# A change to a kernel

A Trainium2 kernel in raw Bass. Each change is traced through the code before it is run; then its result is given, and at the end why.

## The inputs

From the reference program:

~~~python
kernel_name = 'mk_macaron_d1_jaxref_r4_f4f024'
~~~

The reference program's inputs, by name, type and shape:

~~~text
L0_attn_x: float32 [4, 2048, 256]
L0_attn_ln1_w: float32 [256]
L0_attn_qw: float32 [256, 256]
L0_attn_kw: float32 [256, 256]
L0_attn_vw: float32 [256, 256]
L0_attn_bw: float32 [256, 8]
L0_attn_aw: float32 [256, 8]
L0_attn_A_log: float32 [8]
L0_attn_dt_bias: float32 [8]
L0_attn_gw: float32 [256, 256]
L0_attn_onorm_w: float32 [32]
L0_attn_ow: float32 [256, 256]
L0_attn_ln2_w: float32 [256]
L0_attn_fcw: float32 [256, 1024]
L0_attn_pw: float32 [1024, 256]
L0_ffn_router_w: float32 [8, 256]
L0_ffn_wg: float32 [8, 256, 1024]
L0_ffn_wu: float32 [8, 256, 1024]
L0_ffn_wd: float32 [8, 1024, 256]
~~~

## The kernel

This version passes the check below. Parts that the changes do not touch are left out, as marked.

~~~python
from contextlib import ExitStack
import concourse.bass as bass
import numpy as np
from concourse import mybir
from concourse.alu_op_type import AluOpType as ALU
ACT = mybir.ActivationFunctionType
AX = mybir.AxisListType
F32 = mybir.dt.float32
I32 = mybir.dt.int32
P = 128
B, T, D = 4, 2048, 256
N = B * T
TILES = N // P
KD = D // P
E, TOPK, CAP = 8, 2, max(1, int(1.25 * N / 8))
F = 1024
FB = F // P
H, HD = 8, 32
C = 32
NC = P // C
HG = 4
LEVELS = 5
SLOTS = E * CAP
SKIP = SLOTS
G_LEAST = -200.0
RES = 0.5
def constants():
    p = np.arange(P)
    same = (p[:, None] // C) == (p[None, :] // C)
# ... lines 30 to 44 left out
    at, where, parts = 0, {}, []
# ... lines 46 to 53 left out
    def __init__(self, meter, k, turn=0):
        self.meter, self.k, self.turn = meter, k, turn
class Meter:
    def __init__(self, sem, name, unit, each_turn):
        self.sem, self.name, self.unit, self.each_turn, self.k = sem, name, unit, each_turn, 0
        self.ahead = 0 if name.startswith("swdma") else 1
class Phase:
    def __init__(self, prog, name, turns=0):
        self.nc, self.book, self.name, self.turns = prog.nc, prog.book, name, turns
        self.semaphore = lambda n: prog.ctx.enter_context(prog.nc.semaphore(f"{name}_{n}"))
        self.loop = ExitStack()
        self.engines = {"pe": self.nc.tensor, "act": self.nc.scalar, "dve": self.nc.vector, "pool": self.nc.gpsimd, "sp": self.nc.sync}
        self.meters, self.waited, self.owners = {}, {}, {}
    def __enter__(self):
        for name, (unit, each_turn) in sorted(self.book.get((self.name, "meters"), {}).items()):
            m = self.meters[name] = Meter(self.semaphore(name), name, unit, each_turn)
            if self.turns and m.ahead:
                self.nc.sync.sem_inc(m.sem, unit * each_turn)
        self.passed = self.semaphore("passed")
        self.i = self.loop.enter_context(self.nc.Fori(0, self.turns)) if self.turns else 0
        return self
    def meter(self, name, unit):
        if name not in self.meters:
            self.meters[name] = Meter(self.semaphore(name), name, unit, 1)
        return self.meters[name]
    def wait(self, engine, *steps, plain=False):
# ... lines 80 to 86 left out
        for name, at in need.items():
            m = self.meters[name]
            self.waited[engine, name] = at
            self.engines[engine].wait_ge(m.sem, self.i * (m.unit * m.each_turn) + m.unit * at if self.turns else m.unit * at)
            if plain and self.turns:
                self.engines[engine].sem_inc(self.passed, 1)
    def run(self, engine, make, *steps, plain=False):
        self.wait(engine, *steps, plain=plain or engine == "pool")
        m = self.meter(engine, 1)
        m.k += 1
        make().then_inc(m.sem, 1)
        return Step(m, m.k)
    def dma(self, queue, buffer, make, *steps):
        self.wait(queue, *steps, plain=queue in ("pool", "sp"))
        m = self.meter(("swdma_" if queue == "pool" else "dma_") + buffer, 16)
        m.k += 1
        make().then_inc(m.sem, 16)
        return Step(m, m.k)
    def relay(self, engine, *steps):
        self.wait(engine, *steps, plain=engine in ("pool", "sp"))
        m = self.meter(engine, 1)
        m.k += 1
        self.engines[engine].sem_inc(m.sem, 1)
        return Step(m, m.k)
    def pe(self, make, *steps):
        return self.run("pe", make, *steps)
    def act(self, make, *steps):
        return self.run("act", make, *steps)
    def dve(self, make, *steps, plain=False):
        return self.run("dve", make, *steps, plain=plain)
    def pool(self, make, *steps):
        return self.run("pool", make, *steps)
    def release(self, buffer, *steps):
        self.owners[buffer] = steps
    def free(self, buffer):
        if buffer in self.owners or not self.turns:
            return self.owners.get(buffer, ())
        last = self.book.get((self.name, "owners"), {}).get(buffer, ())
        return tuple(Step(self.meters[name], k, -1) for name, k in last)
    def __exit__(self, *error):
# ... lines 127 to 131 left out
        for m in self.meters.values():
            if m.unit == 16:
                self.nc.sync.wait_ge(m.sem, 16 * m.k * (self.turns + m.ahead if self.turns else 1))
        self.nc.all_engine_barrier()
class Program:
    def __init__(self, nc, book, ctx, dram):
# ... lines 138 to 140 left out
        sb = self.sb
        self.bank = ctx.enter_context(nc.psum_tensor("bank", [P, 8, 512], F32))
# ... lines 143 to 146 left out
        self.router = sb("router", [P, KD, E])
# ... lines 148 to 152 left out
        self.logits = sb("logits", [P, E, TILES])
        self.slot = sb("slot", [P, TOPK, TILES], I32)
        self.fetch = sb("fetch", [P, TOPK, TILES], I32)
        self.weight = sb("weight", [P, TOPK, TILES])
    def sb(self, name, shape, dtype=F32):
        return self.ctx.enter_context(self.nc.sbuf_tensor(name, shape, dtype))
    def temp(self, stack, name, shape, dtype=F32):
        self.temps += 1
        return stack.enter_context(self.nc.sbuf_tensor(f"{name}_{self.temps}", shape, dtype))
    def c(self, name):
        at, width = self.where[name]
        return self.const[:, at:at + width]
    def rows(self, name, first, count):
        return self.dram[name][bass.ds(first, count), :].rearrange("(j p) d -> p j d", p=P)
    def start(self):
        nc, dram = self.nc, self.dram
        with Phase(self, "start") as ph, ExitStack() as tmp:
            zero = self.temp(tmp, "zero", [P, 8, D], F32)
            z = ph.dve(lambda: nc.vector.memset(zero[:, :, :], 0.0))
            for name in ("disp1", "disp2"):
                for n in range(SLOTS // (8 * P)):
                    ph.dma("act", "zero", lambda: nc.scalar.dma_start(self.rows(name, n * 8 * P, 8 * P), zero[:, :, :]), z)
            def load(dst, src, **how):
                return ph.dma("sp", "const", lambda: nc.sync.dma_start(dst, src, **how))
            blocks = lambda name: dram[name].rearrange("(k p) f -> p k f", p=P)
            load(self.const[:, :], dram["const"])
            load(self.level[:, :, :], dram["level"].rearrange("p (s i) -> p s i", s=LEVELS))
            load(self.router[:, :, :], blocks("router_t"))
            for w, a, b in ((self.w_qk, "qw", "kw"), (self.w_vg, "vw", "gw"), (self.w_ba, "bw", "aw")):
                half = w.shape[2] // 2
                load(w[:, :, 0:half], blocks(a))
                load(w[:, :, half:], blocks(b))
            load(self.w_o[:, :, :], blocks("ow"))
            load(self.w_fc[:, :, :], blocks("fcw"))
            load(self.w_p[:, :, :], blocks("pw"))
            load(self.ln1[:, :], dram["ln1_w"].rearrange("(k p) -> p k", p=P), allow_slow_non_contiguous=True)
            load(self.ln2[:, :], dram["ln2_w"].rearrange("(k p) -> p k", p=P), allow_slow_non_contiguous=True)
            load(self.onorm[:, :], dram["onorm_w"].partition_broadcast(P))
            load(self.decay[:, :], dram["A_log"].partition_broadcast(P))
            last = load(self.dt_bias[:, :], dram["dt_bias"].partition_broadcast(P))
            e = ph.act(lambda: nc.scalar.activation(self.decay[:, :], self.decay[:, :], ACT.Exp), last)
            ph.dve(lambda: nc.vector.tensor_scalar(self.decay[:, :], self.decay[:, :], -1.0, None, ALU.mult), e)
    def route_first(self):
        nc = self.nc
        J, U = 4, 2
        with ExitStack() as tmp:
            sb = lambda n, s: self.temp(tmp, n, s, F32)
            x4 = [sb(f"x4_{u}", [P, J, D]) for u in range(U)]
            xn = [sb(f"xn_{u}", [P, J, D]) for u in range(U)]
            xt = [sb(f"xt_{u}", [P, J, KD, P]) for u in range(U)]
            st = [sb(f"st_{u}", [P, J, 6]) for u in range(U)]
            mv = [sb(f"mv_{u}", [P, J, 2]) for u in range(U)]
            rs = [sb(f"rs_{u}", [P, J]) for u in range(U)]
            with Phase(self, "route1", TILES // (J * U)) as ph:
                for u in range(U):
                    row = ph.i * (J * U * P) + u * J * P
                    x = ph.dma("sp", f"x{u}", lambda: nc.sync.dma_start(x4[u][:, :, :], self.rows("x", row, J * P)), *ph.free(f"x4_{u}"))
                    for j in range(J):
                        s = ph.dve(lambda: nc.vector.bn_stats(st[u][:, j, :], x4[u][:, j, :]), x, *ph.free(f"st{u}"))
                    for j in range(J):
                        s = ph.dve(lambda: nc.vector.bn_aggr(mv[u][:, j, :], st[u][:, j, :]), s, *ph.free(f"mv{u}"), plain=True)
                    r = self.rsqrt(ph, rs[u][:, :], mv[u][:, :, 1], 1.0, 1e-5, s, *ph.free(f"mv{u}"))
                    ph.release(f"st{u}", s)
                    for j in range(J):
                        n = ph.dve(lambda: nc.vector.tensor_scalar(xn[u][:, j, :], x4[u][:, j, :], mv[u][:, j, 0:1], rs[u][:, j:j + 1],
                                                                   ALU.subtract, ALU.mult), r, *ph.free(f"xn{u}"))
                    ph.release(f"x4_{u}", n)
                    ph.release(f"mv{u}", n)
                    kept = ph.dma("sp", f"xn{u}", lambda: nc.sync.dma_start(self.rows("xn", row, J * P), xn[u][:, :, :]), n)
                    for j in range(J):
                        for k in range(KD):
                            o = self.bank[:, 2 * u + j // 2, (j % 2 * KD + k) * P:(j % 2 * KD + k + 1) * P]
                            t = ph.pe(lambda: nc.tensor.transpose(o, xn[u][:, j, k * P:(k + 1) * P], self.c("ident")), n, *ph.free(f"xt bank{u}"))
                    ph.release(f"xn{u}", kept, t)
                    for j in range(0, J, 2):
                        e = ph.act(lambda: nc.scalar.activation(xt[u][:, j:j + 2, :, :].rearrange("p j k t -> p (j k t)"), self.bank[:, 2 * u + j // 2, :], ACT.Copy),
                                   t, *ph.free(f"xt{u}"))
                    ph.release(f"xt bank{u}", e)
                    for j in range(J):
                        for k in range(KD):
                            m = ph.pe(lambda: nc.tensor.matmul(self.bank[:, 4 + u, j * E:(j + 1) * E], xt[u][:, j, k, :], self.router[:, k, :],
                                                               start=k == 0, stop=k == KD - 1), e, *ph.free(f"logit bank{u}"))
                    ph.release(f"xt{u}", m)
                    l = ph.dve(lambda: nc.vector.tensor_copy(self.logits[:, :, bass.ds(ph.i * (J * U) + u * J, J)],
                                                             self.bank[:, 4 + u, 0:J * E].rearrange("p (j e) -> p e j", e=E)), m, )
                    ph.release(f"logit bank{u}", l)
    def rsqrt(self, ph, out, in_, scale, eps, *steps):
        nc = self.nc
        a = ph.pool(lambda: nc.gpsimd.tensor_scalar(out, in_, scale, eps, ALU.mult, ALU.add), *steps)
        half = self.c("minus_half")[:, 0:out.free_size()]
        return ph.pool(lambda: nc.gpsimd.tensor_tensor(out, out, half, ALU.pow), a)
    def choose(self, name):
        nc, v, c = self.nc, self.nc.vector, self.c
        with ExitStack() as tmp:
# ... lines 247 to 260 left out
            with Phase(self, name) as ph:
                last = [()]
                def dve(make, *steps):
                    last[0] = (ph.dve(make, *last[0], *steps),)
                    return last[0][0]
                A = lambda t: t[:, :, :]
# ... lines 267 to 288 left out
                def total(src, out_bank, width, lhs="ones"):
                    x = last[0][0]
                    return ph.pe(lambda: nc.tensor.matmul(bank[out_bank][:, 0:width], c(lhs), src, start=True, stop=True), x)
# ... lines 292 to 306 left out
                def before(mask, out, tmp_):
                    total(flat(mask), 1, E * TILES, "before")
                    x = total(flat(mask), 2, E * TILES)
                    dve(lambda: v.tensor_copy(flat(tmp_), bank[2]), x)
                    dve(lambda: v.tensor_tensor_scan(flat(out), c("not_first_tile"), flat(tmp_), 0.0, ALU.mult, ALU.add))
                    dve(lambda: tt(A(out), A(out), A(tmp_), ALU.subtract))
                    dve(lambda: tt(A(out), A(out), psum(1), ALU.add), x)
# ... lines 314 to 350 left out
    def experts(self, name, disp, eo):
        nc, U, W = self.nc, 2, 256
        CH = CAP // W
        v = nc.vector
        with ExitStack() as tmp:
# ... lines 356 to 364 left out
            with Phase(self, name, E // U) as ph:
# ... lines 366 to 391 left out
                def load_rows(n):
                    par = n % 2
                    row = (ph.i * U + n // CH) * CAP + n % CH * W
                    return ph.dma("sp", f"d{par}", lambda: nc.sync.dma_start(d[par][:, :, :], self.rows(disp, row, W)), *ph.free(f"d{par}"))
                pending = None
                for n in range(U * CH):
# ... lines 398 to 410 left out
                    for r in range(FB // 2):
# ... lines 412 to 424 left out
                        out = act[par][:, 2 * r:2 * r + 2, :].rearrange("p f w -> p (f w)")
                        h = ph.act(lambda: nc.scalar.activation(th[q][:, :], gb, ACT.Tanh, scale=0.5), done["g"], *ph.free(f"th{q}"))
                        a = ph.dve(lambda: v.scalar_tensor_tensor(th[q][:, :], th[q][:, :], 1.0, gb, ALU.add, ALU.mult), h)
                        b = ph.dve(lambda: v.tensor_tensor(out, th[q][:, :], ub, ALU.mult), a, done["u"], *ph.free(f"act{par}"))
                        ph.release(f"g bank{q}", a)
                        ph.release(f"u bank{q}", b)
                        ph.release(f"th{q}", b)
                        acts.append(b)
                    ph.release(f"dT{par}", m)
# ... lines 434 to 437 left out
    def combine(self, ph, x, e, w, steps, out):
        v = self.nc.vector
        a = ph.dve(lambda: v.tensor_scalar(e[0], e[0], w[0], None, ALU.mult), *steps)
        a = ph.dve(lambda: v.scalar_tensor_tensor(e[0], e[1], w[1], e[0], ALU.mult, ALU.add), a)
        return ph.dve(lambda: v.scalar_tensor_tensor(out, e[0], RES, x, ALU.mult, ALU.add), a)
    def finish(self, eo):
        nc, U = self.nc, 4
        with ExitStack() as tmp:
            sb = lambda n, s, d=F32: self.temp(tmp, n, s, d)
            x = [sb(f"fx{u}", [P, D]) for u in range(U)]
# ... lines 448 to 450 left out
            wt = sb("fwt", [P, TOPK, U])
            with Phase(self, "finish", TILES // U) as ph:
                tile = ph.i * U
                a = ph.pool(lambda: nc.gpsimd.tensor_copy(at[:, :, :], self.fetch[:, :, bass.ds(tile, U)]), *ph.free("at"))
                w = ph.pool(lambda: nc.gpsimd.tensor_copy(wt[:, :, :], self.weight[:, :, bass.ds(tile, U)]), *ph.free("wt"))
                for u in range(U):
                    rows = self.dram["x2"][bass.ds((tile + u) * P, P), :]
                    xs = ph.dma("sp", f"x{u}", lambda: nc.sync.dma_start(x[u][:, :], rows), *ph.free(f"x{u}"))
                    g = [ph.dma("pool", f"e{u}", lambda: nc.gpsimd.indirect_dma_start(
                        out=e[u][k][:, :], out_offset=None, in_=self.dram[eo][:, :],
                        in_offset=bass.IndirectOffsetOnAxis(ap=at[:, k, u:u + 1], axis=0)), a, *ph.free(f"e{u}")) for k in range(TOPK)]
                    o = self.combine(ph, x[u][:, :], (e[u][0][:, :], e[u][1][:, :]), (wt[:, 0, u:u + 1], wt[:, 1, u:u + 1]),
                                     (xs, *g, w, *ph.free(f"y{u}")), y[u][:, :])
                    ph.release(f"x{u}", o)
                    ph.release(f"e{u}", o)
                    rows_out = self.dram["out"][bass.ds((tile + u) * P, P), :]
                    s = ph.dma("sp", f"y{u}", lambda: nc.sync.dma_start(rows_out, y[u][:, :]), o)
                    ph.release(f"y{u}", s)
                ph.release("at", o)
                ph.release("wt", o)
    def attention(self, eo):
        nc, v, g_, sc = self.nc, self.nc.vector, self.nc.gpsimd, self.nc.scalar
        c, bank = self.c, self.bank
        with ExitStack() as tmp:
            sb = lambda n, s, d=F32: self.temp(tmp, n, s, d)
            two = lambda n, s, d=F32: [sb(f"{n}{q}", s, d) for q in range(2)] * 2
            four = lambda n, s, d=F32: [sb(f"{n}{q}", s, d) for q in range(B)]
            one = lambda n, s, d=F32: [sb(n, s, d)] * B
            x_in, e0, e1 = (two(n, [P, D]) for n in ("x_in", "e0", "e1"))
            at, wt = two("at", [P, TOPK], I32), two("wt", [P, TOPK])
            x1, xa, gg = four("x1", [P, D]), four("xa", [P, D]), four("gg", [P, H, HD])
            nw, vb, kc = (four(n, [P, H, HD]) for n in ("nw", "vb", "kc"))
            gamma, qgT = four("gamma", [P, 3 * H]), four("qgT", [P, 2, P])
            st, mv, small, junk, th = ({z: sb(n + z, s) for z in "fb"} for n, s in
                                       (("st", [P, 6]), ("mv", [P, 2]), ("small", [P, 4]), ("junk", [P, D]), ("th", [P, 512])))
            h, hT, sq = one("h", [P, D]), one("hT", [P, KD, P]), one("sq", [P, 512])
            qk, vg = one("qk", [P, 2 * H, HD]), one("vg", [P, 2 * H, HD])
            tiny, ba = one("tiny", [P, 10, H]), one("ba", [P, 2 * H])
            rq, ro = one("rq", [P, 2 * H]), one("ro", [P, H])
            gv, gx, dc = one("gv", [P, H, HD]), one("gx", [P, H, HD]), one("dc", [P, H, HD])
            kb, qg = one("kb", [P, H, HD]), one("qg", [P, H, HD])
            dm, bq, kT = two("dm", [P, H, P]), two("bq", [P, 2, 2, P]), two("kT", [P, 2, P])
            NT, X, R = one("NT", [P, H, P]), one("X", [P, H, P]), one("R", [P, H, P])
            Y, Bt, WT = two("Y", [P, H, P]), two("Bt", [P, H, P]), one("WT", [P, 2, P])
            us, sm, os_, og, ogT = one("us", [P, H * HD]), one("sm", [P, 2, P]), one("os", [P, D]), one("og", [P, D]), one("ogT", [P, KD, P])
            x1a, h2, h2T, aT = one("x1a", [P, D]), one("h2", [P, D]), one("h2T", [P, KD, P]), one("aT", [P, FB, P])
            x2, xn2, xn2T = two("x2", [P, D]), two("xn2", [P, D]), one("xn2T", [P, KD, P])
            S = [sb(f"S{b}", [P, 2, P]) for b in range(B)]
            flat = lambda t: t[:, :, :].rearrange("p a b -> p (a b)")
            over_hd = lambda t: t.unsqueeze(2).to_broadcast([P, t.shape[1], HD])
            per4 = lambda m: m.unsqueeze(1).to_broadcast([P, HG, P])
            def stages(ph):
                row = lambda n: (ph.i + n // B) * P + n % B * T
                tile = lambda n: (ph.i + n // B) + n % B * (T // P)
                def norm(x, out, z, steps, free):
                    s = ph.dve(lambda: v.bn_stats(st[z][:, :], x), *steps, *ph.free(f"st{z}"))
                    s = ph.dve(lambda: v.bn_aggr(mv[z][:, :], st[z][:, :]), s, *ph.free(f"mv{z}"), plain=True)
                    ph.release(f"st{z}", s)
                    r = self.rsqrt(ph, small[z][:, 0:1], mv[z][:, 1:2], 1.0, 1e-5, s, *ph.free(f"small0{z}"))
                    n = ph.dve(lambda: v.tensor_scalar(out, x, mv[z][:, 0:1], small[z][:, 0:1], ALU.subtract, ALU.mult), r, *free)
                    ph.release(f"mv{z}", n)
                    ph.release(f"small0{z}", n)
                    return n
                def rms(x, out, z, steps, free):
                    a = ph.act(lambda: sc.activation(junk[z][:, :], x, ACT.Square, accum_out=small[z][:, 1:2]), *steps, *ph.free(f"junk{z}"), *ph.free(f"small1{z}"))
                    ph.release(f"junk{z}", a)
                    r = self.rsqrt(ph, small[z][:, 1:2], small[z][:, 1:2], 1.0 / D, 1e-6, a)
                    n = ph.dve(lambda: v.tensor_scalar(out, x, small[z][:, 1:2], None, ALU.mult), r, *free)
                    ph.release(f"small1{z}", n)
                    return n
                def transpose(x, out, no, name, steps, scale=None):
                    for k in range(KD):
                        t = ph.pe(lambda: nc.tensor.transpose(bank[:, no, k * P:(k + 1) * P], x[:, k * P:(k + 1) * P], c("ident")), *steps, *ph.free(f"bank{no}"))
                    if scale is None:
                        e = ph.act(lambda: sc.activation(flat(out), bank[:, no, 0:KD * P], ACT.Copy), t, *ph.free(name))
                    else:
                        for k in range(KD):
                            e = ph.act(lambda: sc.activation(out[:, k, :], bank[:, no, k * P:(k + 1) * P], ACT.Copy, scale=scale[:, k:k + 1]), t, *ph.free(name))
                    ph.release(f"bank{no}", e)
                    return t, e
                def fetch(n):
                    b, q = n % B, n % 2
                    ia = ph.pool(lambda: g_.tensor_copy(at[q][:, :], self.fetch[:, :, bass.ds(tile(n), 1)].rearrange("p k t -> p (k t)")), *ph.free(f"fetched{q}"))
                    iw = ph.pool(lambda: g_.tensor_copy(wt[q][:, :], self.weight[:, :, bass.ds(tile(n), 1)].rearrange("p k t -> p (k t)")), *ph.free(f"fetched{q}"))
                    xs = ph.dma("sp", f"x{q}", lambda: nc.sync.dma_start(x_in[q][:, :], self.dram["x"][bass.ds(row(n), P), :]), *ph.free(f"fetched{q}"))
                    for k, e in enumerate((e0[q], e1[q])):
                        got = ph.dma("pool", f"e{q}", lambda: g_.indirect_dma_start(
                            out=e[:, :], out_offset=None, in_=self.dram[eo][:, :],
                            in_offset=bass.IndirectOffsetOnAxis(ap=at[q][:, k:k + 1], axis=0)), ia, *ph.free(f"fetched{q}"))
                    yield 4
                    ph.release(f"fetch{b}", iw, ph.relay("sp", xs, got))
                def front(n):
                    b, q = n % B, n % 2
                    x = self.combine(ph, x_in[q][:, :], (e0[q][:, :], e1[q][:, :]), (wt[q][:, 0:1], wt[q][:, 1:2]),
                                     (*ph.free(f"fetch{b}"), *ph.free(f"x1{b}")), x1[b][:, :])
                    ph.release(f"fetched{q}", x)
                    yield 1.5
                    a = norm(x1[b][:, :], xa[b][:, :], "f", (x,), ph.free(f"xa{b}"))
                    yield 2.5
                    a = rms(xa[b][:, :], h[b][:, :], "f", (a,), ph.free("h"))
# ... lines 551 to 596 left out
                    bs = d(lambda: v.tensor_scalar(half_beta, beta, 0.5, None, ALU.mult), x)
                    pv = ph.pool(lambda: g_.tensor_tensor(gv[b][:, :, :], over_hd(g), c("within").unsqueeze(1).to_broadcast([P, H, HD]), ALU.mult), gs, *ph.free("gv"))
                    px = ph.pool(lambda: g_.tensor_copy(gx[b][:, :, :], over_hd(g)), gs, *ph.free("gx"))
                    yield 1.5
                    a = ph.act(lambda: sc.activation(sq[b][:, :], flat(qk[b]), ACT.Square), silu[0], *ph.free("sq"))
                    a = ph.dve(lambda: v.tensor_reduce(rq[b][:, :], sq[b][:, :].rearrange("p (h k) -> p h k", k=HD), AX.X, ALU.add), a, *ph.free("rq"))
                    ph.release("sq", a)
                    a = self.rsqrt(ph, rq[b][:, :], rq[b][:, :], 1.0, 4e-6, a)
# ... lines 605 to 607 left out
                    sums = bank[:, 3, 16:16 + 3 * H]
                    ph.pe(lambda: nc.tensor.matmul(sums[:, 0:H], c("upto"), g, start=True, stop=True), gs, *ph.free("bank3"))
                    ph.pe(lambda: nc.tensor.matmul(sums[:, H:2 * H], c("after"), g, start=True, stop=True), gs)
                    for k in range(2):
                        m = ph.pe(lambda: nc.tensor.matmul(sums[:, 2 * H + NC * k:2 * H + NC * (k + 1)], gx[b][:, HG * k:HG * (k + 1), :].rearrange("p a b -> p (a b)"),
                                                           c("chunk"), start=True, stop=True), px)
                    ms = ph.pe(lambda: nc.tensor.matmul(bank[:, 3, 128:128 + H * HD], c("after"), flat(gv[b]), start=True, stop=True), pv)
                    ph.release("gv", ms)
                    ph.release("gx", ms)
                    ga = ph.act(lambda: sc.activation(gamma[b][:, :], sums, ACT.Exp), ms, *ph.free(f"gamma{b}"))
                    gd = ph.act(lambda: sc.activation(flat(dc[b]), bank[:, 3, 128:128 + H * HD], ACT.Exp), ms, *ph.free("dc"))
                    ph.release("bank3", gd)
                    yield 2.5
                    dms = ph.pool(lambda: g_.tensor_tensor(dm[b][:, :, :].rearrange("p h (c i) -> p h c i", c=NC),
                                                           dc[b][:, :, :].unsqueeze(2).to_broadcast([P, H, NC, HD]),
                                                           c("causal").rearrange("p (c i) -> p c i", c=NC).unsqueeze(1).to_broadcast([P, H, NC, HD]), ALU.mult),
                                  gd, *ph.free(f"dm{q}"))
                    ph.release("dc", dms)
                    qn, kn, vv, gate = qk[b][:, 0:H, :], qk[b][:, H:, :], vg[b][:, 0:H, :], vg[b][:, H:, :]
                    down, up = gamma[b][:, 0:H], gamma[b][:, H:2 * H]
                    on = {"pool": (ph.pool, g_), "dve": (ph.dve, v)}
                    times = lambda engine, out, x, y, *s: on[engine][0](lambda: on[engine][1].tensor_tensor(out[:, :, :], x, over_hd(y), ALU.mult), *s)
                    skb = times("dve", kb[b], kn, beta, qkn, bs, *ph.free("kb"))
                    sqg = times("dve", qg[b], qn, down, qkn, ga, *ph.free("qg"))
                    yield 1.5
                    x = ph.dve(lambda: v.tensor_scalar(ng, down, -1.0, None, ALU.mult), ga)
                    snw = times("dve", nw[b], kb[b][:, :, :], ng, skb, x, *ph.free(f"nw{b}"))
                    skc = times("pool", kc[b], kn, up, qkn, ga, *ph.free(f"kc{b}"))
                    svb = times("pool", vb[b], vv, half_beta, silu[1], bs, *ph.free(f"vb{b}"))
                    ph.release("tiny", snw, ms, svb)
                    sgg = ph.pool(lambda: g_.tensor_tensor(gg[b][:, :, :], gate, self.onorm[:, :].unsqueeze(1).to_broadcast([P, H, HD]), ALU.mult), silu[1], *ph.free(f"gg{b}"))
                    ph.release("vg", sgg, svb)
                    yield 2
                    f2 = lambda t: t.rearrange("p h k -> p (h k)")
                    for k in range(2):
                        for m_, src in ((0, f2(kb[b][:, :, :])), (1, f2(qn))):
                            t0 = ph.pe(lambda: nc.tensor.transpose(bank[:, 2, (2 * k + m_) * P:(2 * k + m_ + 1) * P], src[:, k * P:(k + 1) * P], c("ident")),
                                       skb, qkn, *ph.free("bank2"))
                    x0 = ph.act(lambda: sc.activation(bq[b][:, :, :, :].rearrange("p a b t -> p (a b t)"), bank[:, 2, :], ACT.Copy), t0, *ph.free(f"bq{q}"))
                    ph.release("bank2", x0)
                    for k in range(2):
                        for m_, src in ((0, f2(kn)), (1, f2(qg[b][:, :, :]))):
                            t1 = ph.pe(lambda: nc.tensor.transpose(bank[:, 3, (2 * m_ + k) * P:(2 * m_ + k + 1) * P], src[:, k * P:(k + 1) * P], c("ident")),
                                       sqg, *ph.free("bank3"))
                    ph.release("kb", t0, snw)
                    ph.release("qg", t1)
                    ph.release("qk", t1, skc)
                    y1 = ph.dve(lambda: v.tensor_copy(flat(kT[b]), bank[:, 3, 0:2 * P]), t1, *ph.free(f"kT{q}"))
                    y2 = ph.dve(lambda: v.tensor_copy(flat(qgT[b]), bank[:, 3, 2 * P:4 * P]), t1, *ph.free(f"qgT{b}"))
                    ph.release("bank3", y2)
                    ph.release(f"front{b}", x0, y2, dms, snw, svb, skc, sgg, ga)
                    yield 2.5
                def solve(n):
                    b, q = n % B, n % 2
                    ready_in = ph.free(f"front{b}")
                    for k in range(2):
                        for r in range(HG):
                            gm = ph.pe(lambda: nc.tensor.matmul(bank[:, r, 2 * P * k:2 * P * (k + 1)], kT[b][HD * r:HD * (r + 1), k, :],
                                                                bq[b][HD * r:HD * (r + 1), k, :, :].rearrange("p a t -> p (a t)"), start=True, stop=True),
                                       *ready_in, *ph.free(f"bank{r}"))
                    ph.release(f"bq{q}", gm)
                    ph.release(f"kT{q}", gm)
                    nt = {}
                    for k in range(2):
                        heads = slice(HG * k, HG * (k + 1))
                        nt[k] = ph.dve(lambda: v.scalar_tensor_tensor(NT[b][:, heads, :], bank[:, 0:HG, 2 * P * k:2 * P * k + P], -1.0, dm[b][:, heads, :],
                                                                      ALU.mult, ALU.mult), gm, *ready_in, *ph.free("NT"))
                        bt = ph.dve(lambda: v.tensor_tensor(Bt[b][:, heads, :], bank[:, 0:HG, 2 * P * k + P:2 * P * (k + 1)], dm[b][:, heads, :], ALU.mult),
                                    gm, *ready_in, *ph.free(f"Bt{q}"))
                    for r in range(HG):
                        ph.release(f"bank{r}", bt)
                    ph.release(f"dm{q}", bt)
                    yield 6
                    ready = {}
                    for k in range(2):
                        heads = slice(HG * k, HG * (k + 1))
                        y = ph.pool(lambda: g_.tensor_copy(Y[b][:, heads, :], per4(c("ident"))), *ph.free(f"Y{q}"))
                        ready[k] = ph.dve(lambda: v.copy_predicated(Y[b][:, heads, :], per4(self.level[:, 0, :]), NT[b][:, heads, :]), y, nt[k], plain=True)
                    yield 1.5
                    f3 = lambda t: t.rearrange("p h k -> p (h k)")
                    got = {}
                    for s in range(1, LEVELS):
                        for k in range(2):
                            for r in range(HG):
                                t = ph.pe(lambda: nc.tensor.transpose(bank[:, k, r * P:(r + 1) * P], Y[b][:, HG * k + r, :], c("ident")), ready[k], *ph.free(f"bank{k}"))
                            got[k] = ph.act(lambda: sc.activation(f3(X[b][:, HG * k:HG * (k + 1), :]), bank[:, k, :], ACT.Copy), t, *ph.free(f"X{k}"))
                            yield 0.8
                        for k in range(2):
                            for r in range(HG):
                                m = ph.pe(lambda: nc.tensor.matmul(bank[:, k, r * P:(r + 1) * P], NT[b][:, HG * k + r, :], X[b][:, HG * k + r, :], start=True, stop=True), got[k])
                            ph.release(f"X{k}", m)
                            got[k] = ph.act(lambda: sc.activation(f3(R[b][:, HG * k:HG * (k + 1), :]), bank[:, k, :], ACT.Copy), m, *ph.free(f"R{k}"))
                            yield 1.2
                        for k in range(2):
                            for r in range(HG):
                                m = ph.pe(lambda: nc.tensor.matmul(bank[:, k, r * P:(r + 1) * P], R[b][:, HG * k + r, :], Y[b][:, HG * k + r, :], start=True, stop=True), got[k])
                            ph.release(f"R{k}", m)
                            ready[k] = ph.dve(lambda: v.copy_predicated(Y[b][:, HG * k:HG * (k + 1), :], per4(self.level[:, s, :]),
                                                                        bank[:, k, :].rearrange("p (r t) -> p r t", r=HG)), m, plain=True)
                            ph.release(f"bank{k}", ready[k])
                            yield 1.2
                    ph.release("NT", m)
                    ph.release(f"solve{b}", ready[1], bt)
                def back(n):
                    b, q = n % B, n % 2
                    got = (*ph.free(f"front{b}"), *ph.free(f"solve{b}"))
                    for k in range(2):
                        for r in range(HG):
                            m = ph.pe(lambda: nc.tensor.matmul(bank[HD * r:HD * (r + 1), 4, k * P:(k + 1) * P], nw[b][:, HG * k + r, :], Y[b][:, HG * k + r, :], start=True, stop=True),
                                      *got, *ph.free("bank4"))
                    ph.release(f"nw{b}", m)
                    w = ph.act(lambda: sc.activation(flat(WT[b]), bank[:, 4, 0:2 * P], ACT.Copy), m, *ph.free("WT"))
                    ph.release("bank4", w)
                    yield 2
                    for hd in range(H):
                        m = ph.pe(lambda: nc.tensor.matmul(bank[:, 5, hd * HD:(hd + 1) * HD], Y[b][:, hd, :], vb[b][:, hd, :], start=hd == 0, stop=False, skip_group_check=True),
                                  *got, *ph.free("bank5"))
                    ph.release(f"vb{b}", m)
                    ph.release(f"Y{q}", m)
                    yield 2
                    prev = ph.free(f"S{b}")
                    for ch in range(NC):
                        part = slice(C * ch, C * (ch + 1))
                        for k in range(2):
                            mu = ph.pe(lambda: nc.tensor.matmul(bank[part, 5, k * P:(k + 1) * P], WT[b][:, k, part], S[b][:, k, :], start=False, stop=True, skip_group_check=True),
                                       w, *prev)
                        u = ph.act(lambda: sc.activation(us[b][part, :], bank[part, 5, 0:D], ACT.Copy), mu, *ph.free("us"))
                        for k in range(2):
                            mo = ph.pe(lambda: nc.tensor.matmul(bank[part, 7, k * P:(k + 1) * P], qgT[b][:, k, part], S[b][:, k, :], start=k == 0, stop=False, skip_group_check=True),
                                       *prev, *ph.free("bank7"))
                        yield 1
                        for k in range(2):
                            ms = ph.pe(lambda: nc.tensor.matmul(bank[:, 6, k * P:(k + 1) * P], kc[b][part, HG * k:HG * (k + 1), :].rearrange("p a b -> p (a b)"),
                                                                us[b][part, k * P:(k + 1) * P], start=True, stop=True), u, *ph.free("bank6"))
                        x = ph.dve(lambda: v.tensor_tensor(sm[b][:, :, :], bank[:, 6, 0:2 * P].rearrange("p (n t) -> p n t", n=2),
# ... lines 743 to 754 left out
                    ph.release(f"gamma{b}", x)
                    ph.release("bank5", u)
                    for hd in range(H):
                        m = ph.pe(lambda: nc.tensor.matmul(bank[:, 7, hd * HD:(hd + 1) * HD], Bt[b][:, hd, :], us[b][:, hd * HD:(hd + 1) * HD], start=False, stop=True,
                                                           skip_group_check=True), u)
                    ph.release("us", m)
                    ph.release(f"Bt{q}", m)
                    o = bank[:, 7, 0:D]
                    a = ph.act(lambda: sc.activation(os_[b][:, :], o, ACT.Square), m, *ph.free("os"))
                    a = ph.dve(lambda: v.tensor_reduce(ro[b][:, :], os_[b][:, :].rearrange("p (h k) -> p h k", k=HD), AX.X, ALU.add), a, *ph.free("ro"))
                    ph.release("os", a)
                    a = self.rsqrt(ph, ro[b][:, :], ro[b][:, :], 1.0 / HD, 1e-6, a)
                    yield 4
                    o3 = og[b][:, :].rearrange("p (h k) -> p h k", k=HD)
                    a = ph.dve(lambda: v.tensor_tensor(o3, o.rearrange("p (h k) -> p h k", k=HD), over_hd(ro[b][:, :]), ALU.mult), a, *ph.free("og"))
                    ph.release("bank7", a)
                    ph.release("ro", a)
# ... lines 772 to 776 left out
                    for k in range(KD):
                        m = ph.pe(lambda: nc.tensor.matmul(bank[:, 5, 0:D], ogT[b][:, k, :], self.w_o[:, k, :], start=k == 0, stop=k == KD - 1), e, *ph.free("bank5"))
                    ph.release("ogT", m)
                    a = ph.dve(lambda: v.scalar_tensor_tensor(x1a[b][:, :], bank[:, 5, 0:D], RES * 0.5, xa[b][:, :], ALU.mult, ALU.add), m, *ph.free("x1a"))
                    ph.release("bank5", a)
                    ph.release(f"xa{b}", a)
                    yield 1.5
                    a = rms(x1a[b][:, :], h2[b][:, :], "b", (a,), ph.free("h2"))
                    yield 2
                    t, e = transpose(h2[b], h2T[b], 4, "h2T", (a,), self.ln2)
                    ph.release("h2", t)
                    yield 1.5
                    acts = []
                    for k2 in range(2):
                        for f in range(4):
                            for k in range(KD):
                                fb = 4 * k2 + f
                                m = ph.pe(lambda: nc.tensor.matmul(bank[:, 6 + k2, f * P:(f + 1) * P], self.w_fc[:, k, fb * P:(fb + 1) * P], h2T[b][:, k, :],
                                                                   start=k == 0, stop=k == KD - 1), e, *ph.free(f"bank{6 + k2}"))
                        a = ph.act(lambda: sc.activation(th["b"][:, :], bank[:, 6 + k2, :], ACT.Tanh, scale=0.5), m, *ph.free("thb"))
                        a = ph.dve(lambda: v.scalar_tensor_tensor(aT[b][:, 4 * k2:4 * k2 + 4, :].rearrange("p f t -> p (f t)"), th["b"][:, :], 1.0, bank[:, 6 + k2, :],
                                                                  ALU.add, ALU.mult), a, *ph.free("aT"))
                        ph.release("thb", a)
                        ph.release(f"bank{6 + k2}", a)
                        acts.append(a)
                        yield 2
                    ph.release("h2T", m)
                    for f in range(FB):
                        m = ph.pe(lambda: nc.tensor.matmul(bank[:, 5, 0:D], aT[b][:, f, :], self.w_p[:, f, :], start=f == 0, stop=f == FB - 1), acts[f // 4], *ph.free("bank5"))
                        if f == FB // 2 - 1:
                            yield 1
                    ph.release("aT", m)
                    a = ph.dve(lambda: v.scalar_tensor_tensor(x2[b][:, :], bank[:, 5, 0:D], RES * 0.5, x1a[b][:, :], ALU.mult, ALU.add), m, *ph.free(f"x2{q}"))
                    ph.release("bank5", a)
                    ph.release("x1a", a)
                    a = ph.dve(lambda: v.tensor_tensor(x2[b][:, :], x2[b][:, :], x1[b][:, :], ALU.add), a)
                    ph.release(f"x1{b}", a)
                    kept = ph.dma("sp", f"x2{q}", lambda: nc.sync.dma_start(self.dram["x2"][bass.ds(row(n), P), :], x2[b][:, :]), a)
                    yield 3
                    a = norm(x2[b][:, :], xn2[b][:, :], "b", (a,), ph.free(f"xn2{q}"))
                    ph.release(f"x2{q}", kept, a)
                    kept = ph.dma("sp", f"xn2{q}", lambda: nc.sync.dma_start(self.dram["xn"][bass.ds(row(n), P), :], xn2[b][:, :]), a)
                    yield 2.5
                    t, e = transpose(xn2[b], xn2T[b], 4, "xn2T", (a,))
                    ph.release(f"xn2{q}", kept, t)
                    yield 1
                    for k in range(KD):
                        m = ph.pe(lambda: nc.tensor.matmul(bank[:, 5, 0:E], xn2T[b][:, k, :], self.router[:, k, :], start=k == 0, stop=k == KD - 1), e, *ph.free("bank5"))
                    ph.release("xn2T", m)
                    a = ph.dve(lambda: v.tensor_copy(self.logits[:, :, bass.ds(tile(n), 1)].rearrange("p e t -> p (e t)"), bank[:, 5, 0:E]), m)
                    ph.release("bank5", a)
                return fetch, front, solve, back
            def together(*streams):
                live = [[0.0, k, s] for k, s in enumerate(streams)]
                while live:
                    one_ = min(live, key=lambda t: t[:2])
                    cost = next(one_[2], None)
                    if cost is None:
                        live.remove(one_)
                    else:
                        one_[0] += cost
            with Phase(self, "attention_first") as ph:
                fetch, front, solve, back = stages(ph)
                for b in range(B):
                    ph.dve(lambda: v.memset(S[b][:, :, :], 0.0))
                together(fetch(0))
                together(fetch(1), front(0))
                together(fetch(2), front(1), solve(0))
            with Phase(self, "attention", T // P) as ph:
                fetch, front, solve, back = stages(ph)
                for b in range(B):
                    together(back(b), solve(b + 1), front(b + 2), fetch(b + 3))
    def build(self):
        self.start()
        self.route_first()
        self.choose("choose1")
        self.scatter("scatter1", "disp1")
        self.experts("experts1", "disp1", "eo")
        self.attention("eo")
        self.choose("choose2")
        self.scatter("scatter2", "disp2")
        self.experts("experts2", "disp2", "eo2")
        self.finish("eo2")
DRAM_IN = {
    "x": (N, D), "ln1_w": (D,), "qw": (D, D), "kw": (D, D), "vw": (D, D), "bw": (D, H), "aw": (D, H), "A_log": (H,), "dt_bias": (H,),
    "gw": (D, D), "onorm_w": (HD,), "ow": (D, D), "ln2_w": (D,), "fcw": (D, F), "pw": (F, D),
    "router_t": (D, E), "wg": (E * D, F), "wu": (E * D, F), "wd": (E * F, D),
}
SCRATCH = {"xn": (N, D), "disp1": (SLOTS, D), "disp2": (SLOTS, D), "eo": (SLOTS, D), "eo2": (SLOTS, D), "x2": (N, D)}
def build(nc, book, parts=None):
    const, _, level = constants()
    dram = {n: nc.dram_tensor(f"in_{n}", s, F32, kind="ExternalInput").ap() for n, s in DRAM_IN.items()}
    dram["const"] = nc.dram_tensor("in_const", const.shape, F32, kind="ExternalInput").ap()
    dram["level"] = nc.dram_tensor("in_level", level.shape, I32, kind="ExternalInput").ap()
    for n, s in SCRATCH.items():
        dram[n] = nc.dram_tensor(f"tmp_{n}", s, F32, kind="Internal").ap()
    dram["out"] = nc.dram_tensor("out", (N, D), F32, kind="ExternalOutput").ap()
    with ExitStack() as ctx:
        p = Program(nc, book, ctx, dram)
        (parts or Program.build)(p)
    return nc
def layout(inputs):
    a = {n: np.ascontiguousarray(inputs["L0_attn_" + n]) for n in DRAM_IN if "L0_attn_" + n in inputs}
    a["x"] = a["x"].reshape(N, D)
    a["router_t"] = np.ascontiguousarray(np.transpose(inputs["L0_ffn_router_w"]))
    for n in ("wg", "wu", "wd"):
        w = np.ascontiguousarray(inputs["L0_ffn_" + n])
        a[n] = w.reshape(w.shape[0] * w.shape[1], w.shape[2])
    const, _, level = constants()
    a["const"], a["level"] = const, level
    return {f"in_{n}": x for n, x in a.items()}
def kernel(**inputs):
    import concourse.bacc as bacc
    from concourse.bass_utils import run_bass_kernel_spmd
    book = {}
    build(bacc.Bacc("TRN2", target_bir_lowering=False, num_devices=1), book)
    nc = build(bacc.Bacc("TRN2", target_bir_lowering=False, num_devices=1), book)
    r = run_bass_kernel_spmd(nc, [layout(inputs)], core_ids=[0])
    return r.results[0]["out"].reshape(B, T, D)
~~~

## The check

Each version is built for the chip and then run in the instruction-level simulator with its race detector on. The run must end, and the outputs must be finite and agree with the reference within bounds. A version can fail by a data race, a semaphore race, a deadlock, NaN or inf, wrong values, a read of memory that it has not written, or a refusal by the build. The simulator fills memory that was never written with NaN and refuses most reads of bytes that still belong to an earlier tile. The race detector takes semaphore waits and drains, with what follows from them, as order. Queue order serves between TensorE's matmuls and transposes, except in the row-tile case below; on another engine it does not order a compute instruction's write after an earlier compute instruction's read, whatever the distance. It also counts as data races, when nothing orders them, two engines on one PSUM bank and 32-partition quadrant, reads included; two matmuls from different row tiles of one tiling mode into one bank and quadrant; and two Pool instructions in which different Q7 cores both read or both write the same 16 partitions, the cores being counted from each operand's start partition. A wait on an engine's compute instruction covers its earlier compute instructions. Most reads of SBUF or PSUM bytes last written under another tensor's name are refused, padding included.

## Change 1, to the kernel above

~~~diff
--- before.py
+++ after.py
@@ -481,7 +481,7 @@
             x1, xa, gg = four("x1", [P, D]), four("xa", [P, D]), four("gg", [P, H, HD])
             nw, vb, kc = (four(n, [P, H, HD]) for n in ("nw", "vb", "kc"))
             gamma, qgT = four("gamma", [P, 3 * H]), four("qgT", [P, 2, P])
-            st, mv, small, junk, th = ({z: sb(n + z, s) for z in "fb"} for n, s in
+            st, mv, small, junk, th = ({z: sb(n + z, s) for z in "fbr"} for n, s in
                                        (("st", [P, 6]), ("mv", [P, 2]), ("small", [P, 4]), ("junk", [P, D]), ("th", [P, 512])))
             h, hT, sq = one("h", [P, D]), one("hT", [P, KD, P]), one("sq", [P, 512])
             qk, vg = one("qk", [P, 2 * H, HD]), one("vg", [P, 2 * H, HD])
@@ -660,24 +660,24 @@
                 def solve(n):
                     b, q = n % B, n % 2
                     ready_in = ph.free(f"front{b}")
+                    nt = {}
                     for k in range(2):
                         for r in range(HG):
-                            gm = ph.pe(lambda: nc.tensor.matmul(bank[:, r, 2 * P * k:2 * P * (k + 1)], kT[b][HD * r:HD * (r + 1), k, :],
+                            gm = ph.pe(lambda: nc.tensor.matmul(bank[:, 2 * k + r // 2, r % 2 * 2 * P:(r % 2 + 1) * 2 * P], kT[b][HD * r:HD * (r + 1), k, :],
                                                                 bq[b][HD * r:HD * (r + 1), k, :, :].rearrange("p a t -> p (a t)"), start=True, stop=True),
-                                       *ready_in, *ph.free(f"bank{r}"))
+                                       *ready_in, *ph.free(f"bank{2 * k + r // 2}"))
+                        heads = slice(HG * k, HG * (k + 1))
+                        gram = bank[:, 2 * k:2 * k + 2, :].rearrange("p n (r a t) -> p a (n r) t", r=2, a=2)
+                        nt[k] = ph.dve(lambda: v.scalar_tensor_tensor(NT[b][:, heads, :], gram[:, 0, :, :], -1.0, dm[b][:, heads, :],
+                                                                      ALU.mult, ALU.mult), gm, *ready_in, *ph.free("NT"))
+                        bt = ph.dve(lambda: v.tensor_tensor(Bt[b][:, heads, :], gram[:, 1, :, :], dm[b][:, heads, :], ALU.mult),
+                                    gm, *ready_in, *ph.free(f"Bt{q}"))
+                        ph.release(f"bank{2 * k}", bt)
+                        ph.release(f"bank{2 * k + 1}", bt)
+                        yield 2.5
                     ph.release(f"bq{q}", gm)
                     ph.release(f"kT{q}", gm)
-                    nt = {}
-                    for k in range(2):
-                        heads = slice(HG * k, HG * (k + 1))
-                        nt[k] = ph.dve(lambda: v.scalar_tensor_tensor(NT[b][:, heads, :], bank[:, 0:HG, 2 * P * k:2 * P * k + P], -1.0, dm[b][:, heads, :],
-                                                                      ALU.mult, ALU.mult), gm, *ready_in, *ph.free("NT"))
-                        bt = ph.dve(lambda: v.tensor_tensor(Bt[b][:, heads, :], bank[:, 0:HG, 2 * P * k + P:2 * P * (k + 1)], dm[b][:, heads, :], ALU.mult),
-                                    gm, *ready_in, *ph.free(f"Bt{q}"))
-                    for r in range(HG):
-                        ph.release(f"bank{r}", bt)
                     ph.release(f"dm{q}", bt)
-                    yield 6
                     ready = {}
                     for k in range(2):
                         heads = slice(HG * k, HG * (k + 1))
@@ -806,26 +806,32 @@
                         if f == FB // 2 - 1:
                             yield 1
                     ph.release("aT", m)
-                    a = ph.dve(lambda: v.scalar_tensor_tensor(x2[b][:, :], bank[:, 5, 0:D], RES * 0.5, x1a[b][:, :], ALU.mult, ALU.add), m, *ph.free(f"x2{q}"))
+                    a = ph.dve(lambda: v.scalar_tensor_tensor(x2[b][:, :], bank[:, 5, 0:D], RES * 0.5, x1a[b][:, :], ALU.mult, ALU.add), m,
+                               *ph.free(f"x2 read{q}"), *ph.free(f"x2 kept{q}"))
                     ph.release("bank5", a)
                     ph.release("x1a", a)
                     a = ph.dve(lambda: v.tensor_tensor(x2[b][:, :], x2[b][:, :], x1[b][:, :], ALU.add), a)
                     ph.release(f"x1{b}", a)
                     kept = ph.dma("sp", f"x2{q}", lambda: nc.sync.dma_start(self.dram["x2"][bass.ds(row(n), P), :], x2[b][:, :]), a)
+                    ph.release(f"to route{q}", a)
+                    ph.release(f"x2 kept{q}", kept)
                     yield 3
-                    a = norm(x2[b][:, :], xn2[b][:, :], "b", (a,), ph.free(f"xn2{q}"))
-                    ph.release(f"x2{q}", kept, a)
+                def route(n):
+                    b, q = n % B, n % 2
+                    a = norm(x2[b][:, :], xn2[b][:, :], "r", ph.free(f"to route{q}"), ph.free(f"xn2{q}"))
+                    ph.release(f"x2 read{q}", a)
                     kept = ph.dma("sp", f"xn2{q}", lambda: nc.sync.dma_start(self.dram["xn"][bass.ds(row(n), P), :], xn2[b][:, :]), a)
-                    yield 2.5
-                    t, e = transpose(xn2[b], xn2T[b], 4, "xn2T", (a,))
+                    yield 2
+                    t, e = transpose(xn2[b], xn2T[b], 6, "xn2T", (a,))
                     ph.release(f"xn2{q}", kept, t)
                     yield 1
                     for k in range(KD):
-                        m = ph.pe(lambda: nc.tensor.matmul(bank[:, 5, 0:E], xn2T[b][:, k, :], self.router[:, k, :], start=k == 0, stop=k == KD - 1), e, *ph.free("bank5"))
+                        m = ph.pe(lambda: nc.tensor.matmul(bank[:, 6, KD * P:KD * P + E], xn2T[b][:, k, :], self.router[:, k, :], start=k == 0, stop=k == KD - 1), e)
                     ph.release("xn2T", m)
-                    a = ph.dve(lambda: v.tensor_copy(self.logits[:, :, bass.ds(tile(n), 1)].rearrange("p e t -> p (e t)"), bank[:, 5, 0:E]), m)
-                    ph.release("bank5", a)
-                return fetch, front, solve, back
+                    a = ph.dve(lambda: v.tensor_copy(self.logits[:, :, bass.ds(tile(n), 1)].rearrange("p e t -> p (e t)"), bank[:, 6, KD * P:KD * P + E]), m)
+                    ph.release("bank6", a)
+                    yield 1
+                return fetch, front, solve, back, route
             def together(*streams):
                 live = [[0.0, k, s] for k, s in enumerate(streams)]
                 while live:
@@ -836,16 +842,18 @@
                     else:
                         one_[0] += cost
             with Phase(self, "attention_first") as ph:
-                fetch, front, solve, back = stages(ph)
-                for b in range(B):
-                    ph.dve(lambda: v.memset(S[b][:, :, :], 0.0))
+                fetch, front, solve, back, route = stages(ph)
+                for t in (*S, x2[0], x2[1]):
+                    ph.dve(lambda: v.memset(t[:, :] if len(t.shape) == 2 else t[:, :, :], 0.0))
                 together(fetch(0))
                 together(fetch(1), front(0))
                 together(fetch(2), front(1), solve(0))
             with Phase(self, "attention", T // P) as ph:
-                fetch, front, solve, back = stages(ph)
+                fetch, front, solve, back, route = stages(ph)
                 for b in range(B):
-                    together(back(b), solve(b + 1), front(b + 2), fetch(b + 3))
+                    together(route(b - 1), back(b), solve(b + 1), front(b + 2), fetch(b + 3))
+            with Phase(self, "attention_last") as ph:
+                together(stages(ph)[-1](TILES - 1))
     def build(self):
         self.start()
         self.route_first()
~~~

### Trace

1. The diff, hunk by hunk.
- Temporaries: `for z in "fb"` becomes `"fbr"`, adding `str`, `mvr`, `smallr`, `junkr` and `thr` in SBUF.
- `solve`: the Gram matmuls move from bank `r`, columns `256k`, to bank `2 * k + r // 2`, columns `r % 2 * 256`. NT and Bt are read through a `gram` view after each k. Banks are released per k, and `yield 2.5` twice replaces `yield 6`.
- `back`: the tail is cut off into `route(n)`. The buffer name `x2{q}` splits into `x2 read{q}` and `x2 kept{q}`, and `to route{q}` is new. Scratch `z` becomes "r". The transpose goes to bank 6 instead of 4, and the router matmul to bank 6 columns 256:264 instead of bank 5.
- `attention_first` also zeroes `x2[0]` and `x2[1]`.
- The loop runs `route(b - 1)` beside the others, and a phase `attention_last` runs `route(63)`.

2. Space. The added bytes per partition are 24 + 8 + 16 + 1024 + 2048 = 3120. The full total cannot be formed because `__init__` is partly left out. The growth is small.

3. Does `route(-1)` address the right rows? With b=0, n=-1: `n // B` = -1, `n % B` = 3, `n % 2` = 1. The row is (i-1)·128 + 6144 and the tile is i-1+48. At i=1 that is row 6144, tile 48, which is `back(3)` of turn 0. At i=0 it is row 6016, tile 47, which belongs to batch 2. The x2 read there is the zero memset, so the norm gives 0 · (1e-5)^-0.5 = 0, which is finite. Row 6016 and logits column 47 receive their true value from `route(2)` at i=15, b=3: 15·128 + 4096 = 6016. The earlier DMA is on `dma_xn21`; the next `route(1)` waits for it through `ph.free(f"xn2{q}")`, and DVE work reaches the later DMA through its own wait. The suspicion of a stale row closes there. The final `route(63)` has i=0: row 15·128 + 6144 = 8064, tile 63, q=1, matching `back(3)` of turn 15.

4. Are x2 reads and overwrites ordered? `back(0)` waits for `x2 read0` and `x2 kept0`, from the previous turn's `route(2)` and `back(2)`. `back(1)` waits for `x2 read1`, released by `route(-1)` in the same turn, because stream 0 of `together` is traced first. `back(2)` takes the release of `route(0)` at b=1, and `back(3)` that of `route(1)` at b=2. In turn 0 the previous-turn waits meet the initial `sem_inc` of `unit * each_turn`. `to route1` at b=0 is not yet in owners, so it takes `back(3)` of the turn before. All are consistent. `attention_last` follows `all_engine_barrier`.

5. Can `route` and `back` overlap on bank 6? `transpose` releases bank 6 to `e` before the router matmul, which does not call `free`. Trace costs: route part one ends at 2, part two (transposes) at 3, part three (matmul, logits copy, release of `a`) at 4. `back` part one ends at 2, part two (bank 5) at 4, part three (bank 7) at 5, and only then comes the `ms` matmul with `ph.free("bank6")`. By then the owner is the logits copy. Within route, the matmul waits on `e` and the copy waits on `m`. The release of bank 6 by the FFN of `back` precedes the next route. This closes on the traced costs.

6. Is the `gram` view right? Banks 2k and 2k+1 hold 512 columns each, split as r=2, a=2, t=128. Merging `(n r)` needs n's stride 512 = 2 · 256, r's stride times its count. So head 2n+r reads bank 2k+n, columns 256r + 128a. That matches the matmul's address, with a=0 for kb and a=1 for q. Each DVE instruction has one PSUM input and SBUF `dm` as the other, which is legal.

7. Are bank, kT and bq lifetimes kept? k=0 waits for banks 0 and 1, and k=1 for banks 2 and 3. `bt` covers the earlier NT instruction on the DVE. The release of `bq{q}` and `kT{q}` now comes at trace cost 5. In `front(b + 2)`, the printed yields before the bq write already sum to 11.5, so the release is traced first. Some lines of `front` are left out, and its hidden bank uses are not judged.

8. What are the row tiles of the new Gram matmuls? Both operands are sliced at `HD * r:HD * (r + 1)`, that is partitions 0–31, 32–63, 64–95 and 96–127 for r = 0..3. Each matmul is therefore a K=32 tile at row group r, with 128 output partitions covering all four quadrants. The Trainium skill, on the tensor engine, gives the row tile as following from where the operands start in SBUF.

9. Before the change, the bank was `r`: row tile 0 wrote only bank 0, row tile 1 only bank 1, and so on. The two k share a bank only within one row tile. After the change, by hand:
- k=0, r=0: row tile 0, bank 0, columns 0:256.
- k=0, r=1: row tile 32, bank 0, columns 256:512.
- k=0, r=2 and r=3: row tiles 64 and 96, bank 1.
- k=1: the same pairs in banks 2 and 3.
Does anything stand between r=0 and r=1? Their waits are `*ready_in, *ph.free(f"bank{2 * k + r // 2}")`. Both resolve to the same earlier steps, because bank 0 is released only after the r loop. Neither names the other's `gm`, so no wait on the pe meter separates them. Disjoint columns give no relief: the Trainium skill's PSUM page says different row tiles may not access one bank at the same time, software must synchronize them, and such pairs raise a collision even into one bank × quadrant. The check states that queue order does not serve across row tiles of one tiling mode into one bank and quadrant. The suspicion therefore holds.

10. Do the other changed matmuls share this? The router matmul and the transposes use all 128 partitions, so they have a single row tile. In `back`, the K=32 `kc` matmuls have PE–DVE–PE dependencies through `us` and bank 6 between chunks. Those lines are partly left out and unchanged.

11. Weighing. The routing split, bank 6 sharing and row indexing close. The Gram matmuls put row tiles 0 and 32, then 64 and 96, into one bank and all its quadrants with no wait between. The first instance is `solve(0)` in `attention_first`, before any wrong value could be compared, and it occurs on every schedule. Neither the build nor the waits stop it earlier on the printed lines. The forecast is a data race in PSUM.

Verdict before the run: it fails with a data race (chance of passing: 4 in 100).

### Result

The version failed with a data race.

~~~text
PsumBankConflict: PSUM bank conflict (core 0): PE WRITE(bank) and the earlier PE WRITE(bank) both use PSUM bank 0, partitions 0-31, and nothing orders them: the earlier instruction is PE instruction #2393 and engine PE is only synchronized with PE instructions through #2392. PSUM collision: two Tensor Engine matmuls from different row tiles (stationary operands at SBUF partitions 0 and 32, tiling mode 32x128) write the same PSUM bank quadrant (partitions 0-127 and 0-127) without ordering. The PE array runs different row tiles of one tiling mode concurrently; on trn2 this is NRT error 1004 (PSUM_COLLISION) at 4 or more fp32 columns per matmul and silently wrong sums at 1-2 columns.
Prior Instruction I-3179 :  PE Matmult wait:S[attention_first_pool]>=16 out=[dt.float32@bank_set:[[4096, 128], [1, 256]]] in=[dt.float32@bq0_123_set:[[512, 32], [1, 256]], dt.float32@kT0_125_set:[[256, 32], [1, 128]]] start_tensor_calc=True stop_tensor_calc=True tile_size=(32, 128) tile_position=(0, 0)  update:S[attention_first_pe]++1
Current Instruction I-3180 :  PE Matmult out=[dt.float32@bank_set+256:[[4096, 128], [1, 256]]] in=[dt.float32@bq0_123_set+16384:[[512, 32], [1, 256]], dt.float32@kT0_125_set+8192:[[256, 32], [1, 128]]] start_tensor_calc=True stop_tensor_calc=True tile_size=(32, 128) tile_position=(32, 0)  update:S[attention_first_pe]++1
~~~

## Trying a fix

Step 9 found this fault: PE #2393 and the matmul after it, I-3179 and I-3180, have stationary operands at SBUF partitions 0 and 32, and both write bank 0 with no wait between them. Splitting by bank pair instead of k gives each row tile its own bank.

~~~diff
--- before.py
+++ after.py
@@ -662,17 +662,18 @@
                     ready_in = ph.free(f"front{b}")
                     nt = {}
-                    for k in range(2):
-                        for r in range(HG):
-                            gm = ph.pe(lambda: nc.tensor.matmul(bank[:, 2 * k + r // 2, r % 2 * 2 * P:(r % 2 + 1) * 2 * P], kT[b][HD * r:HD * (r + 1), k, :],
-                                                                bq[b][HD * r:HD * (r + 1), k, :, :].rearrange("p a t -> p (a t)"), start=True, stop=True),
-                                       *ready_in, *ph.free(f"bank{2 * k + r // 2}"))
-                        heads = slice(HG * k, HG * (k + 1))
-                        gram = bank[:, 2 * k:2 * k + 2, :].rearrange("p n (r a t) -> p a (n r) t", r=2, a=2)
-                        nt[k] = ph.dve(lambda: v.scalar_tensor_tensor(NT[b][:, heads, :], gram[:, 0, :, :], -1.0, dm[b][:, heads, :],
-                                                                      ALU.mult, ALU.mult), gm, *ready_in, *ph.free("NT"))
-                        bt = ph.dve(lambda: v.tensor_tensor(Bt[b][:, heads, :], gram[:, 1, :, :], dm[b][:, heads, :], ALU.mult),
-                                    gm, *ready_in, *ph.free(f"Bt{q}"))
-                        ph.release(f"bank{2 * k}", bt)
-                        ph.release(f"bank{2 * k + 1}", bt)
+                    for first in (0, 2):
+                        for k in range(2):
+                            for r in (first, first + 1):
+                                gm = ph.pe(lambda: nc.tensor.matmul(bank[:, r, 2 * P * k:2 * P * (k + 1)], kT[b][HD * r:HD * (r + 1), k, :],
+                                                                    bq[b][HD * r:HD * (r + 1), k, :, :].rearrange("p a t -> p (a t)"), start=True, stop=True),
+                                           *ready_in, *ph.free(f"bank{r}"))
+                        for k in range(2):
+                            heads = slice(HG * k + first, HG * k + first + 2)
+                            nt[k] = ph.dve(lambda: v.scalar_tensor_tensor(NT[b][:, heads, :], bank[:, first:first + 2, 2 * P * k:2 * P * k + P], -1.0, dm[b][:, heads, :],
+                                                                          ALU.mult, ALU.mult), gm, *ready_in, *ph.free("NT"))
+                            bt = ph.dve(lambda: v.tensor_tensor(Bt[b][:, heads, :], bank[:, first:first + 2, 2 * P * k + P:2 * P * (k + 1)], dm[b][:, heads, :], ALU.mult),
+                                        gm, *ready_in, *ph.free(f"Bt{q}"))
+                        ph.release(f"bank{first}", bt)
+                        ph.release(f"bank{first + 1}", bt)
                         yield 2.5
                     ph.release(f"bq{q}", gm)
~~~

Row tile r now writes only bank r, and the two k meet only within one row tile. Banks are still filled, read and released in pairs, 0 and 1, then 2 and 3. The last nt[k] follows every DVE write of its heads, so copy_predicated waits long enough. Four more DVE instructions per solve enter the meters, which count themselves. The remaining risk is a second fault in the untested route split or in left-out bank uses of front; the odds are good. Chance of passing: 85 in 100.

The patched version passed the check.

The run confirms, in the simulator and not on a chip, that a bank per row tile cures the fault. No PE wait was added. Matmuls into banks 2 and 3 may still overlap the DVE reads of banks 0 and 1. Given up are the split by k, so a k's heads are complete only after both bank pairs, and the `gram` view; four DVE instructions are added. The `route` hunks passed along with it, but no run tested them alone.

## Why change 1 failed

The deciding rule comes from the check's text and the Trainium skill's PSUM page: TensorE queue order does not serve across row tiles of one tiling mode into one bank and quadrant. Before the change, `bank[:, r, ...]` protected these lines: each row tile had its own bank, and the two k met only within one row tile. A chip would be harmed: outputs of 256 fp32 columns fall in the class that the page measured as error 1004.

The trace in hindsight. The forecast was right, and steps 8 and 9 decided it. In step 7 the sum recounts (1.5, 2.5, 1.5, 2.5, 1.5 and 2 make 11.5), but it compares different buffers: `front(b + 2)` writes the `bq` of parity `b % 2`, while `solve(b + 1)` releases the other one. The release which that write needs is that of `solve(b)`, traced in an earlier `together`, for b = 1 to 3, and that of `solve(4)` of the turn before for b = 0, so the conclusion stands. Step 4 gives a wrong reason for `back(1)`: `route(-1)` belongs to b=0, whose whole `together` is traced before `back(1)`, so the stream order plays no part. Step 10 is wrong that the path through `us` runs over the DVE: `us` is written by `ph.act`. Step 7 left hidden bank uses of `front` open, and step 10 rested on partly left-out lines of `back`. The patched version keeps the `route` split and passed, which bears out the conclusions of steps 3 to 5 for the simulator only. It drops the `gram` view.

To carry over. When a change repacks outputs of matmuls whose operands start at different 32-partition offsets, check that no two row tiles of one tiling mode write one PSUM bank and quadrant without a wait that covers the earlier one, or an explicit drain, between them, even at disjoint columns.
